# A change to a kernel

A Trainium2 kernel in raw Bass. Each change is traced through the code before it is run; then its result is given, and at the end why.

## The inputs

From the reference program:

~~~python
kernel_name = 'mk_lm_tower_d1_tok_ids768_r4_ff0b1b'
~~~

The reference program's inputs, by name, type and shape:

~~~text
x: int32 [8, 256]
L0_tok_emb: float32 [8000, 192]
L0_tok_Wq: float32 [192, 768]
L0_tok_bq: float32 [768]
L0_tok_Wk: float32 [192, 768]
L0_tok_bk: float32 [768]
L0_tok_Wv: float32 [192, 768]
L0_tok_bv: float32 [768]
L0_tok_Wo: float32 [768, 192]
L0_tok_bo: float32 [192]
L0_tok_W1: float32 [192, 768]
L0_tok_b1: float32 [768]
L0_tok_W2: float32 [768, 192]
L0_tok_b2: float32 [192]
L0_tok_ln1_w: float32 [256, 192]
L0_tok_ln1_b: float32 [256, 192]
L0_tok_ln2_w: float32 [256, 192]
L0_tok_ln2_b: float32 [256, 192]
L0_attn_qkv_w: float32 [576, 192]
L0_attn_qkv_b: float32 [576]
L0_attn_proj_w: float32 [192, 192]
L0_attn_proj_b: float32 [192]
L0_attn_q_norm_w: float32 [16]
L0_attn_k_norm_w: float32 [16]
L0_ffn_gamma_in: float32 [192]
L0_ffn_slots1: float32 [8, 16, 192]
L0_ffn_gamma2: float32 [8, 192]
L0_ffn_w_slot2: float32 [8, 192, 768]
L0_ffn_w1: float32 [8, 4, 192, 1024]
L0_ffn_b1: float32 [8, 4, 1024]
L0_ffn_w2: float32 [8, 4, 512, 192]
L0_ffn_b2: float32 [8, 4, 192]
~~~

## The kernel

This version passes the check below. Parts that the changes do not touch are left out, as marked.

~~~python
from contextlib import ExitStack
import numpy as np
import concourse.bass as bass
from concourse import mybir
ALU = mybir.AluOpType
ACT = mybir.ActivationFunctionType
AX = mybir.AxisListType
F32 = mybir.dt.float32
BF16 = mybir.dt.bfloat16
U32 = mybir.dt.uint32
P = 128
BATCH, SEQ, DIM = 8, 256, 192
# ... lines 13 to 17 left out
HC = TOK_HID // P
HEADS, HDIM = 12, 16
QUADS, QH = 3, 4
SUM = HDIM
GROUP = 64
GPS = SEQ // GROUP
# ... lines 24 to 26 left out
HID = 512
REST = DIM - P
BUFS = 8
# ... lines 30 to 32 left out
ROWS = 4
# ... lines 34 to 50 left out
class Shared:
    def __init__(self):
        self.t = {}
        self.own, self.before = [], []
# ... lines 55 to 57 left out
        self.before, self.before_scope = self.own, self.own_scope
        self.own, self.own_scope = [], ExitStack()
    def stage_semaphore(self, semaphore):
# ... lines 61 to 66 left out
def fold_weights(nc, g):
    g.next_stage()
    with ExitStack() as ctx:
        sb = lambda name, shape, dt=F32: ctx.enter_context(nc.sbuf_tensor(name, shape, dt))
        sem = lambda name: g.stage_semaphore(nc.semaphore(name))
# ... lines 72 to 76 left out
        w2 = sb("w2", [P, HC, DIM])
# ... lines 78 to 85 left out
        loaded_qk = sem("loaded_qk")
        loaded_v = sem("loaded_v")
        loaded_1 = sem("loaded_1")
        loaded_bias = sem("loaded_bias")
        loaded_slots = sem("loaded_slots")
        zeroed = sem("zeroed")
        row_set = sem("row_set")
        folded = sem("folded")
        slots_squared = sem("slots_squared")
        slots_logged = sem("slots_logged")
        slots_rooted = sem("slots_rooted")
        slots_normed = sem("slots_normed")
        slots_turned = sem("slots_turned")
        ident_zeroed = sem("ident_zeroed")
        masks_zeroed = sem("masks_zeroed")
# ... lines 101 to 144 left out
        def _(act):
            act.dma_start(wk_t[:, :, :], g.d["wk_t"]).then_inc(loaded_qk, 16)
            act.dma_start(wo[:, :, :], g.d["wo"]).then_inc(loaded_v, 16)
            act.dma_start(w2[:, :, :], g.d["w2"]).then_inc(loaded_1, 16)
# ... lines 149 to 160 left out
        def _(pe):
# ... lines 162 to 170 left out
            for n, (lhs, rhs, loaded) in enumerate(((wv_t, wo, loaded_v), (w1_t, w2, loaded_1))):
# ... lines 172 to 179 left out
                for c in range(2):
                    bank = g.ps[2 + 2 * n + c]
                    for j in range(HC):
                        last = nc.tensor.matmul(bank[0:AUG, 0:DIM], lhs[:, j, c * HALF:c * HALF + AUG],
                                                rhs[:, j, :], start=(j == 0), stop=(c == 0 and j == HC - 1))
                    if c == 1:
                        last = nc.tensor.matmul(bank[0:AUG, 0:DIM], last_row[:, :], tail_bias[:, n, :],
# ... lines 187 to 214 left out
def keep_busy(nc, g, bank, count):
    for _ in range(count):
        nc.tensor.matmul(g.ps[bank][:, 0:P], g.ident[:, :], g.ident[:, :], start=True, stop=True)
def token_mixer(nc, g):
    g.next_stage()
    with ExitStack() as ctx:
        def sb(name, shape, dt=F32):
            return [ctx.enter_context(nc.sbuf_tensor(f"{name}{s}", shape, dt)) for s in range(WIDE)]
        sem = lambda name: g.stage_semaphore(nc.semaphore(name))
# ... lines 224 to 226 left out
        value = sb("value", [P, TPS, DIM])
# ... lines 228 to 234 left out
        one = lambda name, shape: ctx.enter_context(nc.sbuf_tensor(name, shape, F32))
# ... lines 236 to 240 left out
        tok = {n: sem("tok_" + n) for n in (
            "placed", "turned", "turned_kept", "keys", "keys_kept", "values", "values_kept", "scores",
            "maxed", "exped", "inverted", "probs_turned", "probs_kept", "mixed", "added", "stats1",
            "stats2", "squared", "stats3", "stats_summed", "stats_kept", "var_ready", "logged", "rooted",
            "weighted", "normed", "fed", "gelued", "weight_made", "preset",
            "qk_preset", "zero_summed")}
        def at(i, s, per=1, n=1):
# ... lines 248 to 263 left out
        def _(pool):
# ... lines 265 to 289 left out
            def place(i):
                for s in range(WIDE):
                    pool.wait_ge(tok["added"], 3 * WIDE * (i - 1) + 2 * (s + 1))
                    nc.gpsimd.nop(nofuse=True)
                    nc.gpsimd.tensor_tensor(placed[s][:, :, :], g.h[:, ds(TPS * (WIDE * i + s), TPS), :],
                                            g.t["pos"], ALU.add).then_inc(tok["placed"], 1)
# ... lines 296 to 299 left out
        def _(pe):
            pe.wait_ge(g.consts_set, 2)
            def turn(i, ahead):
                for s in range(WIDE):
                    pe.wait_ge(tok["placed"], at(i, s))
                    if ahead:
                        pe.wait_ge(tok["gelued"], WIDE * (i - 1) + s + 1)
# ... lines 307 to 312 left out
            def body(i, more):
# ... lines 314 to 350 left out
                for s in range(WIDE):
                    pe.wait_ge(tok["probs_kept"], at(i, s))
                    for t in range(TPS):
                        for m in range(TPS):
                            last = nc.tensor.matmul(
                                g.ps[2 * s + 1][:, t * DIM:(t + 1) * DIM], prob_t[s][:, m, t * P:(t + 1) * P],
                                value[s][:, m, :], start=(m == 0), stop=(m == TPS - 1))
                    last.then_inc(tok["mixed"], 1)
# ... lines 359 to 388 left out
        def _(act):
            act.wait_ge(g.consts_set, 2)
            def turned_copy(i, s, which, bank):
                act.wait_ge(tok["turned"], nth(i, s, which))
                nc.scalar.copy(g.xt[s][0:HALF, :, :], g.ps[bank][0:HALF, :].rearrange("p (c n) -> p c n", c=2)
# ... lines 394 to 402 left out
            def body(i, more):
                for s in range(WIDE):
                    act.wait_ge(tok["values"], at(i, s))
                    nc.scalar.copy(value[s][:, :, :],
# ... lines 407 to 418 left out
                for s in range(WIDE):
                    act.wait_ge(tok["fed"], at(i, s))
                    nc.scalar.activation(f_out[s][:, :, :],
                                         g.ps[2 * s][:, 0:TPS * DIM].rearrange("p (t n) -> p t n", t=TPS),
                                         ACT.Gelu).then_inc(tok["gelued"], 1)
# ... lines 424 to 434 left out
        def _(dve):
            dve.wait_ge(g.gathered, 16 * TILES)
            dve.wait_ge(g.mixer_operands_loaded, 16 * len(MIXER_OPERANDS))
            def added(i, which, s):
                return 3 * WIDE * i + (2 * WIDE + s + 1 if which else 2 * (s + 1))
            def sums(s, added):
                dve.wait_ge(tok["added"], added)
                for t in range(TPS):
                    nc.vector.bn_stats(bn[s][:, t, :], y[s][:, t, :]).then_inc(tok["stats1"], 1)
            def stats(i, which):
# ... lines 445 to 452 left out
                nc.vector.tensor_tensor(stat[:, :, 1], stat[:, :, 1], mean_sq[:, :], ALU.add
                                        ).then_inc(tok["stats3"], 1)
            def norm(i, which, weight, bias, out):
# ... lines 456 to 465 left out
                for s in range(WIDE + 1):
# ... lines 467 to 472 left out
                    if s:
                        dve.wait_ge(tok["weighted"], nth(i, s - 1, which))
                        nc.vector.scalar_tensor_tensor(out=out(s - 1), in0=y[s - 1][:, :, :],
                                                       scalar=rstd[:, s - 1:s], in1=bias, op0=ALU.mult, op1=ALU.add
                                                       ).then_inc(tok["normed"], 1)
            for s in range(WIDE):
                nc.vector.tensor_tensor(placed[s][:, :, :], g.h[:, s * TPS:(s + 1) * TPS, :], g.t["pos"], ALU.add
                                        ).then_inc(tok["placed"], 1)
            with dve.Fori(0, BATCH // WIDE) as i:
# ... lines 482 to 486 left out
                for s in range(WIDE):
                    dve.wait_ge(tok["scores"], at(i, s))
                    nc.vector.tensor_reduce(neg_max[s][:, :],
                                            g.ps[2 * s + 1][:, :].rearrange("p (t n) -> p t n", t=TPS),
                                            AX.X, ALU.max, negate=True).then_inc(tok["maxed"], 1)
# ... lines 492 to 498 left out
                for s in range(WIDE):
                    if s:
                        sums(s - 1, added(i, 0, s - 1))
                    dve.wait_ge(tok["mixed"], at(i, s))
                    dve.wait_ge(tok["inverted"], at(i, s))
                    for t in range(TPS):
                        nc.vector.scalar_tensor_tensor(
                            out=y[s][:, t, :], in0=g.ps[2 * s + 1][:, t * DIM:(t + 1) * DIM],
                            scalar=inv_sum[s][:, t:t + 1], in1=placed[s][:, t, :], op0=ALU.mult, op1=ALU.add
                            ).then_inc(tok["added"], 1)
                sums(WIDE - 1, added(i, 0, WIDE - 1))
                stats(i, 0)
                norm(i, 0, g.t["ln_w1"], g.t["ln_b1"], lambda s: y[s][:, :, :])
                for s in range(WIDE):
                    dve.wait_ge(tok["gelued"], at(i, s))
                    nc.vector.tensor_tensor(y[s][:, :, :], y[s][:, :, :], f_out[s][:, :, :], ALU.add
                                            ).then_inc(tok["added"], 1)
                    if s:
                        sums(s - 1, added(i, 1, s - 1))
                sums(WIDE - 1, added(i, 1, WIDE - 1))
# ... lines 519 to 521 left out
def attention(nc, g):
    g.next_stage()
    QK = 2 * TPS * HEADS
    with ExitStack() as ctx:
        sb = lambda name, shape, dt=F32: ctx.enter_context(nc.sbuf_tensor(name, shape, dt))
        sem = lambda name: g.stage_semaphore(nc.semaphore("att_" + name))
# ... lines 528 to 543 left out
        mixed = sb("att_mixed", [P, TPS, HEADS, HDIM])
        mixed_t = g.xt[2]
        S = {n: sem(n) for n in (
# ... lines 547 to 549 left out
            "max_scored", "maxed", "max_turned", "max_kept", "scored", "half_exped", "exped", "mixed", "out_kept",
            "out_turned", "inverted", "divided", "mixed_turned", "mixed_kept", "projected", "added",
            "out_stats", "out_mean_var", "out_logged", "out_rooted", "out_centred", "tokens_made")}
        block = ctx.enter_context(nc.Block())
        MAXES, SCORES, OUT, FRONT = (0, 1), (2, 3), (4, 5), (6, 7)
        flat = lambda a, b: g.psum[:, a:b, :].rearrange("p b n -> p (b n)")
# ... lines 556 to 560 left out
        def quad_cols(n, t, w, quad):
            first = (2 * t + w) * HEADS + quad * QH
            return g.qk[n % 2][:, first:first + QH, :].rearrange("p h d -> p (h d)")
# ... lines 564 to 567 left out
        def _(pe):
# ... lines 569 to 580 left out
            def features(cols, half):
                for t in range(TPS):
                    if half:
                        rows = slice(t * GROUP, (t + 1) * GROUP)
                        last = nc.tensor.matmul(g.ps[FRONT[t]][:, 0:cols.stop - cols.start], x_t[rows, 1, :],
                                                g.t["qkv_w"][rows, 1, cols], start=False, stop=True)
# ... lines 587 to 590 left out
            def make_qk(n):
# ... lines 592 to 594 left out
                features(slice(0, 2 * DIM), half=False)
            def make_qk_rest(n):
                features(slice(0, 2 * DIM), half=True).then_inc(S["qk_made"], 1)
            def make_v(n):
                pe.wait_ge(S["qk_kept"], 2 * n + 2)
                features(slice(2 * DIM, 3 * DIM), half=False)
            def make_v_rest(n):
                features(slice(2 * DIM, 3 * DIM), half=True).then_inc(S["v_made"], 1)
# ... lines 603 to 619 left out
            def scores_and_maxima(score, best):
# ... lines 621 to 637 left out
                for half in range(TPS):
                    if best:
                        for hh in range(2):
                            row = 32 * (2 * bu + hh)
                            last_best = nc.tensor.matmul(
                                g.ps[MAXES[hh]][:, half * SEQ:(half + 1) * SEQ],
                                g.qk_t[bn_ % 2][row:row + HDIM, bq, 0, half * P:(half + 1) * P],
                                g.qk_t[bn_ % 2][row:row + HDIM, bq, 1, :], start=True, stop=True)
                    if score:
                        for hh in range(2):
                            row = 32 * (2 * u + hh)
                            last_score = nc.tensor.matmul(
                                g.ps[SCORES[hh]][:, half * SEQ:(half + 1) * SEQ],
                                g.qk_t[n % 2][row:row + HDIM + 1, q, 1, half * P:(half + 1) * P],
# ... lines 652 to 665 left out
            def mix(n, q):
# ... lines 667 to 671 left out
                if q == 2 and n:
                    pe.wait_ge(S["added"], n)
                bank = g.ps[OUT[q // 2]]
                for m in range(TPS):
                    for j in range(QH):
                        last = nc.tensor.matmul(
                            bank[32 * j:32 * j + 32, (q % 2) * SEQ:(q % 2 + 1) * SEQ],
                            val[n % 2][:, m, QH * q + j, :], prob[j // 2][:, j % 2, m, :],
                            start=(m == 0), stop=(m == TPS - 1))
                last.then_inc(S["mixed"], 1)
# ... lines 682 to 688 left out
            def turn_mixed(n):
                pe.wait_ge(S["divided"], n + 1)
                flat_mixed = mixed[:, :, :, :].rearrange("p t h d -> p t (h d)")
# ... lines 692 to 706 left out
            def warm(n, first, last):
                if n == 0 and first:
                    keep_busy(nc, g, OUT[1], first)
# ... lines 710 to 787 left out
        def _(act):
# ... lines 789 to 816 left out
            def keep_v(n):
                act.wait_ge(S["v_made"], n + 1)
                nc.scalar.copy(val[n % 2][:, :, :, 0:HDIM],
                               g.psum[:, FRONT[0]:FRONT[1] + 1, 0:DIM].rearrange("p t (h d) -> p t h d", d=HDIM)
# ... lines 821 to 825 left out
            def expo(n, q, u):
                act.wait_ge(S["scored"], 2 * (QUADS * n + q) + u + 1)
                if n or q:
                    act.wait_ge(S["mixed"], QUADS * n + q)
# ... lines 830 to 836 left out
            def keep_out(n):
                act.wait_ge(S["mixed"], QUADS * n + QUADS)
# ... lines 839 to 844 left out
            def root_out(n):
                cols = slice(n * TPS, (n + 1) * TPS)
# ... lines 847 to 899 left out
        def _(dve):
# ... lines 901 to 916 left out
            def sum_squares(n):
# ... lines 918 to 920 left out
                nc.vector.tensor_reduce(ss[:, :], sq[:, :, :].rearrange("p t (g d) -> p (t g) d", d=HDIM),
                                        AX.X, ALU.add).then_inc(S["summed"], 1)
# ... lines 923 to 939 left out
            def row_max(n, q, u):
                dve.wait_ge(S["max_scored"], 2 * (QUADS * n + q) + u + 1)
                first = QH * q + 2 * u
                to = g.qk[n % 2][:, :, HDIM].rearrange("p (t w h) -> p w h t", t=TPS, w=2)[:, 0, first:first + 2, :]
                nc.vector.tensor_reduce(to, flat(MAXES[0], MAXES[1] + 1).rearrange("p (h t n) -> p h t n", h=2, n=SEQ),
                                        AX.X, ALU.max, negate=True).then_inc(S["maxed"], 1)
# ... lines 946 to 948 left out
            def divide(n):
                by_head = g.psum[:, OUT[0]:OUT[1] + 1, 0:QUADS * P].rearrange("p t (h c) -> p t h c", c=32)
# ... lines 951 to 957 left out
                nc.vector.tensor_tensor(mixed[:, :, :, :], by_head[:, :, :, 0:HDIM],
                                        inv[:, :, :].unsqueeze(3).broadcast_to((P, TPS, HEADS, HDIM)), ALU.mult
                                        ).then_inc(S["divided"], 1)
            def add(n):
                dve.wait_ge(S["projected"], n + 1)
                state = g.h[:, TPS * n:TPS * (n + 1), :]
                nc.vector.tensor_tensor(state, state,
                                        g.ps[OUT[1]][:, 0:TPS * DIM].rearrange("p (t d) -> p t d", t=TPS), ALU.add
                                        ).then_inc(S["added"], 1)
            def out_stats(n):
                dve.wait_ge(S["added"], n + 1)
# ... lines 969 to 974 left out
            def body(n):
# ... lines 976 to 996 left out
                if prev:
                    add(n - 1)
# ... lines 999 to 1010 left out
            add(BATCH - 1)
# ... lines 1012 to 1048 left out
def first_slots(nc, g):
    g.next_stage()
    with ExitStack() as ctx:
        def sb(name, shape, count):
            return [ctx.enter_context(nc.sbuf_tensor(f"fs_{name}{s}", shape, F32)) for s in range(count)]
        sem = lambda name: g.stage_semaphore(nc.semaphore("fs_" + name))
        one = lambda name, shape: ctx.enter_context(nc.sbuf_tensor("fs_" + name, shape, F32))
# ... lines 1056 to 1071 left out
        S = {n: sem(n) for n in (
            "centred", "weighted", "turned", "kept", "logits",
# ... lines 1074 to 1079 left out
        FEATS = lambda t: slice(1 + t * DIM, 1 + (t + 1) * DIM)
        AND_ONE = lambda t: slice(t * (DIM + 1), (t + 1) * (DIM + 1))
        def slots_of(gr):
            t = gr // 2
            first = t * (DIM + 1) + 1 - t
            return g.ps[SLOTS[gr % 2]][:, first:first + DIM]
        def chunks(t):
            return ((slice(0, P), 2 * t), (slice(0, REST) if t == 0 else slice(REST, P), 1))
        block = ctx.enter_context(nc.Block())
        @block.tensor
        def _(pe):
            def turn(n):
                if n >= NX:
                    pe.wait_ge(S["weighted"], n - NX + 1)
                if n in (1, 2):
                    pe.wait_ge(S["kept"], n)
# ... lines 1096 to 1101 left out
            def logits(n):
                pe.wait_ge(S["kept"], n + 1)
                if n >= 2:
                    pe.wait_ge(S["comb_exped"], TPS * (n - 1))
                for part in range(2):
                    for to_slots in (True, False):
                        for t in range(TPS):
                            rows, c = chunks(t)[part]
                            of_x, of_phi = x_t[n % 2][rows, c, :], g.phi_t[rows, c, :]
                            lhs, rhs = (of_phi, of_x) if to_slots else (of_x, of_phi)
                            first = 0 if to_slots else P
                            last = nc.tensor.matmul(g.ps[LOGITS(n)[t]][:, first:first + P], lhs, rhs,
                                                    start=(part == 0 and to_slots), stop=(part == 1),
                                                    skip_group_check=True)
                last.then_inc(S["logits"], 1)
            def turn_comb(n):
                pe.wait_ge(S["combined"], n + 1)
                pe.wait_ge(S["kept"], min(n + 4, BATCH))
# ... lines 1120 to 1123 left out
            def turn_disp(n):
                pe.wait_ge(S["disp_exped"], GPS * (n + 1))
                pe.wait_ge(S["kept"], min(n + 3, BATCH))
# ... lines 1127 to 1132 left out
            def make_slots(n):
# ... lines 1134 to 1136 left out
                for t in range(TPS):
                    for half in range(2):
                        rows = slice(GROUP * half, GROUP * (half + 1))
                        last = nc.tensor.matmul(g.ps[SLOTS[half]][:, AND_ONE(t)], disp[n % 2][rows, t, :],
                                                x[n % NX][rows, AND_ONE(t)], start=True, stop=True)
# ... lines 1142 to 1151 left out
            def turn_means(n):
                pe.wait_ge(S["mean_rows_kept"], n + 1)
                for c in range(2):
                    last = nc.tensor.transpose(g.ps[MEANS][:, 2 * P + c * P:2 * P + (c + 1) * P],
                                               mean_rows[n % 2][:, c * REST:c * REST + P], g.ident[:, :])
# ... lines 1157 to 1183 left out
        def _(act):
            act.wait_ge(g.consts_set, 2)
            def keep(n):
                act.wait_ge(S["turned"], n + 1)
                if n >= 2:
                    act.wait_ge(S["logits"], n - 1)
                nc.scalar.copy(x_t[n % 2][:, :, :], g.ps[TURN][:, 0:3 * P].rearrange("p (c n) -> p c n", c=3)
                               ).then_inc(S["kept"], 1)
            def disp_exp(n):
# ... lines 1193 to 1195 left out
                for gr in range(GPS):
                    t, half = gr // 2, gr % 2
                    nc.scalar.activation(disp_t[n % 2][:, gr * GROUP:(gr + 1) * GROUP],
                                         g.ps[LOGITS(n)[t]][:, half * GROUP:(half + 1) * GROUP], ACT.Exp,
                                         bias=neg_slot[:, n, t, half:half + 1]).then_inc(S["disp_exped"], 1)
# ... lines 1201 to 1227 left out
            keep(0)
            keep(1)
            for n in range(BATCH + 2):
                if n < BATCH:
                    disp_exp(n)
                if n + 2 < BATCH:
                    keep(n + 2)
# ... lines 1235 to 1242 left out
        def _(dve):
            def maxima(n):
                dve.wait_ge(S["logits"], n + 1)
                both = g.psum[:, LOGITS(n)[0]:LOGITS(n)[1] + 1, :]
                nc.vector.tensor_reduce(neg_slot[:, n, :, :], both[:, :, 0:P].rearrange("p t (h n) -> p t h n", h=2),
                                        AX.X, ALU.max, negate=True).then_inc(S["maxed"], 1)
                nc.vector.tensor_reduce(neg_tok[:, n, :], both[:, :, P:2 * P],
                                        AX.X, ALU.max, negate=True).then_inc(S["maxed"], 1)
# ... lines 1251 to 1269 left out
            def keep_means(n):
                dve.wait_ge(S["means_turned"], n + 1)
                for c, to, of in ((0, slice(0, P), slice(0, P)), (1, slice(REST, P), slice(REST, P)),
                                  (1, slice(0, REST), slice(REST, P))):
# ... lines 1274 to 1325 left out
def load_expert(sp, g, n):
    b = n % BUFS
    sp.dma_start(g.w1[b][:, :], g.d["w1"][n // E2, n % E2]).then_inc(g.w1_loaded[b], 16)
    sp.dma_start(g.w2[b][:, :, :], g.d["w2e"][n // E2, n % E2]).then_inc(g.w2_loaded[b], 16)
def second_slots(nc, g):
    g.next_stage()
    with ExitStack() as ctx:
        def sb(name, shape, count):
            return [ctx.enter_context(nc.sbuf_tensor(f"ss_{name}{s}", shape, F32)) for s in range(count)]
        sem = lambda name: g.stage_semaphore(nc.semaphore("ss_" + name))
        one = lambda name: ctx.enter_context(nc.sbuf_tensor("ss_" + name, [P, E1, E2], F32))
# ... lines 1337 to 1339 left out
        S = {n: sem(n) for n in ("made", "squared", "logged", "rooted", "normed", "turned", "kept_v", "kept_s")}
# ... lines 1341 to 1343 left out
        def parts(k, c):
            cols = slice(k * E2 * MEAN, (k + 1) * E2 * MEAN)
            for part, to, of, odd in ((0, slice(0, P), slice(0, P), 0),
                                      (1, slice(REST, P), slice(0, REST), 1)) if c == 0 else (
                                     (2, slice(0, P), slice(0, P), 1), (1, slice(0, REST), slice(REST, P), 0)):
                yield (g.se2_t[to, part, :, cols].rearrange("p q (e m) -> p e q m", e=E2),
# ... lines 1350 to 1352 left out
        def _(sp):
            for k in range(SLOT_BUFS, E1):
                sp.wait_ge(S["made"], k - SLOT_BUFS + 1)
# ... lines 1356 to 1358 left out
        def _(pe):
            def make(k):
# ... lines 1361 to 1368 left out
                for b, part in ((0, slice(0, REST)), (1, slice(REST, P))):
                    last = nc.tensor.matmul(g.ps[MADE(k) + b][:, 0:COLS], means[part, 1, :],
                                            weight[part, 2 * COLS:3 * COLS], start=False, stop=True)
                last.then_inc(S["made"], 1)
            def turn(k):
# ... lines 1374 to 1376 left out
                for c in range(2):
                    for e in range(E2):
                        last = nc.tensor.transpose(g.ps[TURN[c]][:, e * P:(e + 1) * P],
                                                   se[k % 2][:, e, c * REST:c * REST + P], g.ident[:, :])
# ... lines 1381 to 1390 left out
        def _(act):
            def root(k):
                act.wait_ge(S["made"], k + 1)
# ... lines 1394 to 1402 left out
            def keep(k):
                act.wait_ge(S["turned"], k + 1)
                for out, of in parts(k, 1):
                    nc.scalar.copy(out, of).then_inc(S["kept_s"], 1)
            for k in range(E1 + 2):
                if k < E1:
                    root(k)
                if k >= 2:
                    keep(k - 2)
        @block.vector
        def _(dve):
            def norm(k):
# ... lines 1415 to 1417 left out
                nc.vector.tensor_tensor(
                    se[k % 2][:, :, :].rearrange("p (b e) d -> p b e d", b=2),
                    g.psum[:, MADE(k):MADE(k) + 2, 0:COLS].rearrange("p b (e d) -> p b e d", e=2),
                    factor[:, k, :].rearrange("p (b e) -> p b e", b=2).unsqueeze(3).broadcast_to((P, 2, 2, DIM)),
                    ALU.mult).then_inc(S["normed"], 1)
            def keep(k):
                dve.wait_ge(S["turned"], k + 1)
                for out, of in parts(k, 0):
                    nc.vector.tensor_copy(out, of).then_inc(S["kept_v"], 1)
            for k in range(E1 + 1):
                if k < E1:
                    norm(k)
                if k >= 1:
                    keep(k - 1)
def second_dispatch(nc, g):
    g.next_stage()
    with ExitStack() as ctx:
        def sb(name, shape, dt=F32):
            return [ctx.enter_context(nc.sbuf_tensor(f"sd_{name}{s}", shape, dt)) for s in range(W)]
        sem = lambda name: g.stage_semaphore(nc.semaphore("sd_" + name))
        one = lambda name: ctx.enter_context(nc.sbuf_tensor("sd_" + name, [P, BATCH, GPS], F32))
# ... lines 1439 to 1446 left out
        S = {n: sem(n) for n in (
# ... lines 1448 to 1452 left out
        cols4 = lambda bank: bank.rearrange("p (g n) -> p g n", g=GPS)
# ... lines 1454 to 1458 left out
        def _(pe):
            def turn_yn(n):
# ... lines 1461 to 1463 left out
                for q in range(PAIRS):
                    for c in range(3):
                        first = (3 * q + c) * P
                        last = nc.tensor.transpose(g.ps[TURN[q]][:, c * P:(c + 1) * P], flat[:, first:first + P],
                                                   g.ident[:, :])
                last.then_inc(S["yn_turned"], 1)
            def make_logits(n):
# ... lines 1471 to 1473 left out
                for q in range(PAIRS):
                    for odd in range(2):
                        nc.tensor.matmul(g.ps[LOGITS[odd]][:, q * P:(q + 1) * P], yn_t[n % W][:, q, 2 * odd, :],
                                         g.se2_t[:, 2 * odd, n * PAIRS + q, :], start=(q == 0), stop=False,
                                         skip_group_check=True)
                for q in range(PAIRS):
                    for odd, part in ((0, slice(0, REST)), (1, slice(REST, P))):
                        last = nc.tensor.matmul(g.ps[LOGITS[odd]][:, q * P:(q + 1) * P], yn_t[n % W][part, q, 1, :],
                                                g.se2_t[part, 1, n * PAIRS + q, :], start=False, stop=True,
                                                skip_group_check=True)
# ... lines 1484 to 1506 left out
            def make_inputs(n):
# ... lines 1508 to 1513 left out
                for gr in range(GPS):
                    for rows in (slice(0, REST), slice(REST, P)):
                        last = nc.tensor.matmul(g.ps[INPUTS[1]][rows, gr * P:(gr + 1) * P],
# ... lines 1517 to 1538 left out
        def inputs(n, c):
            out = g.slots2_t[:, c, :, :, n * GPS:(n + 1) * GPS]
# ... lines 1541 to 1577 left out
                if n + 1 < BATCH:
                    keep_yn(n + 1)
                row_exp(n)
                col_exp(n)
                if n:
                    keep_inputs(n - 1)
            keep_disp(BATCH - 1)
            keep_inputs(BATCH - 1)
        @block.vector
        def _(dve):
            def keep_yn(n):
                dve.wait_ge(S["yn_turned"], n + 1)
                if n >= W:
                    dve.wait_ge(S["logits_made"], n - W + 1)
                nc.vector.tensor_copy(yn_t[n % W][:, 1, :, :], g.ps[TURN[1]][:, 0:3 * P].rearrange("p (c n) -> p c n", c=3)).then_inc(S["yn_kept_v"], 1)
            def mask(n):
                dve.wait_ge(S["logits_made"], n + 1)
                if n >= W:
                    dve.wait_ge(S["row_exped"], GPS * (n - W + 1))
                    dve.wait_ge(S["logits_turned"], n - W + 1)
                nc.vector.tensor_tensor(logits[n % W][:, :, :].rearrange("p (q o) n -> p o q n", o=2),
                                        g.psum[:, LOGITS[0]:LOGITS[1] + 1, 0:PAIRS * P].rearrange(
                                            "p o (q n) -> p o q n", q=PAIRS),
                                        g.block_mask[:, :].unsqueeze(1).unsqueeze(1).broadcast_to((P, 2, PAIRS, P)),
                                        ALU.add
                                        ).then_inc(S["masked"], 1)
                dve.wait_ge(S["masked"], n + 1)
                nc.vector.tensor_reduce(neg_row[:, n, :], logits[n % W][:, :, :], AX.X, ALU.max, negate=True
                                        ).then_inc(S["row_maxed"], 1)
            def col_max(n):
                dve.wait_ge(S["logits_turned"], n + 1)
                nc.vector.tensor_reduce(neg_col[:, n, :], cols4(g.ps[SHARED]), AX.X, ALU.max, negate=True
                                        ).then_inc(S["col_maxed"], 1)
            def invert_row(n):
                dve.wait_ge(S["row_exped"], GPS * (n + 1))
                nc.vector.reciprocal(inv_row[:, n, :], sum_row[:, n, :]).then_inc(S["row_inverted"], 1)
            def dispatch(n):
                dve.wait_ge(S["col_exped"], GPS * (n + 1))
                nc.vector.reciprocal(inv_col[:, n, :], sum_col[:, n, :]).then_inc(S["col_inverted"], 1)
                dve.wait_ge(S["col_inverted"], n + 1)
                nc.vector.tensor_tensor(disp_t[n % W][:, :, :], disp_t[n % W][:, :, :],
                                        inv_col[:, n, :].unsqueeze(2).broadcast_to((P, GPS, P)), ALU.mult
                                        ).then_inc(S["dispatched"], 1)
            def keep_inputs(n):
                dve.wait_ge(S["inputs_made"], n + 1)
                out, of = inputs(n, 0)
                nc.vector.tensor_copy(out, of).then_inc(S["inputs_kept_v"], 1)
            def keep_weights(n):
                dve.wait_ge(S["weights_made"], n + 1)
                nc.vector.tensor_copy(g.mix_t[:, n * SEQ:(n + 1) * SEQ], g.ps[WEIGHTS][:, 0:SEQ]
                                      ).then_inc(S["weights_kept"], 1)
            keep_yn(0)
            for n in range(BATCH):
                mask(n)
                if n + 1 < BATCH:
                    keep_yn(n + 1)
                col_max(n)
                invert_row(n)
                if n:
                    keep_inputs(n - 1)
                dispatch(n)
                keep_weights(n)
            keep_inputs(BATCH - 1)
        @block.gpsimd
        def _(pool):
            for n in range(BATCH):
                pool.wait_ge(S["row_inverted"], n + 1)
                part = g.comb_t[:, n * SEQ:(n + 1) * SEQ].rearrange("p (g n) -> p g n", g=GPS)
                nc.gpsimd.tensor_tensor(part, part, inv_row[:, n, :].unsqueeze(2).broadcast_to((P, GPS, GROUP)),
                                        ALU.mult).then_inc(S["comb_scaled"], 1)
def experts(nc, g):
    g.next_stage()
    HB = HID // P
    N = E1 * E2
    with ExitStack() as ctx:
        def sb(name, shape, dt=F32):
            return [ctx.enter_context(nc.sbuf_tensor(f"ex_{name}{u}", shape, dt)) for u in range(2)]
        sem = lambda name: g.stage_semaphore(nc.semaphore("ex_" + name))
        gelu = sb("gelu", [P, HID])
        act_t = sb("act_t", [P, HID])
        rows = [ctx.enter_context(nc.sbuf_tensor(f"ex_rows{u}", [P, DIM], F32)) for u in range(ROWS)]
        g.w1 += [ctx.enter_context(nc.sbuf_tensor(f"w1_{b}", [P, 3 * HID], F32)) for b in range(EARLY, BUFS)]
        g.w2 += [ctx.enter_context(nc.sbuf_tensor(f"w2_{b}", [P, HID // P, DIM], F32)) for b in range(EARLY, BUFS)]
# ... lines 1661 to 1672 stand in the diff
                if n + 1 < N:
                    early(n + 1)
                late(n)
        def move_rows(eng, n, members):
            for m in members:
                eng.dma_start(g.yn[n * MEAN + m:n * MEAN + m + 1, :, :],
                              rows[n % ROWS][m * NGROUPS:(m + 1) * NGROUPS, :]).then_inc(moved, 16)
        @block.sync
        def _(sp):
            for n in range(EARLY, BUFS):
                load_expert(sp, g, n)
            g.clear_before(sp)
            for n in range(BUFS, N):
                sp.wait_ge(S["made"], n - BUFS + 1)
                load_expert(sp, g, n)
            for n in range(LAST, N):
                sp.wait_ge(S["kept"], n + 1)
                move_rows(sp, n, range(0, MEAN // 2))
            for count, n in enumerate(by_bank):
                sp.wait_ge(S["added"], count + 1)
                sp.dma_start(g.out[:, n * TPS:(n + 1) * TPS, :], g.h[:, n * TPS:(n + 1) * TPS, :]).then_inc(stored, 16)
            sp.wait_ge(stored, 16 * BATCH)
        @block.tensor
        def _(pe):
            def hidden(n):
                e = n % BUFS
                x = g.slots2_t[:, :, n, :, :].rearrange("p c m g -> p c (m g)")
                pe.wait_ge(g.w1_loaded[e], 16 * (n // BUFS + 1))
# ... lines 1701 to 1717 stand in the diff
                pe.wait_ge(S["acted"], HB * (n + 1))
                pe.wait_ge(g.w2_loaded[e], 16 * (n // BUFS + 1))
# ... lines 1720 to 1727 stand in the diff
                    r0, t = GROUP * (gr % 2), gr // 2
                    cols = slice(n * SEQ + gr * GROUP, n * SEQ + (gr + 1) * GROUP)
                    last = nc.tensor.matmul(g.ps[n][r0:r0 + GROUP, t * DIM:(t + 1) * DIM], g.mix_t[:, cols], moving(gr),
                                            start=(first and t == 0), stop=not first, skip_group_check=True)
# ... lines 1732 to 1743 stand in the diff
                mix(n, lambda gr: g.t["b2"], True)
            pe.wait_ge(gathered, 16 * (E1 - 1))
            pe.wait_ge(moved, 16 * MEAN * E2)
            for n in by_bank:
                mix(n, lambda gr: g.yn[:, n * GPS + gr, :], False).then_inc(S["mixed"], 1)
        @block.scalar
        def _(act):
            def gate(n):
                act.wait_ge(S["hidden"], n + 1)
                if n >= 2:
                    act.wait_ge(S["acted"], HB * (n - 1))
                for j in range(HB):
                    nc.scalar.activation(gelu[n % 2][:, j * P:(j + 1) * P], gate_bank(n)[:, j * P:(j + 1) * P],
                                         ACT.Gelu_apprx_tanh, bias=g.t["b1"][:, n, HB + j:HB + j + 1]
                                         ).then_inc(S["gelued"], 1)
            def store(n):
                act.wait_ge(S["kept"], n + 1)
                if n >= LAST:
                    move_rows(act, n, range(MEAN // 2, MEAN))
                else:
                    act.dma_start(g.scratch[n // E2, n % E2], rows[n % ROWS][:, :]).then_inc(written[n % ROWS], 16)
            pipeline(gate, store)
        @block.vector
        def _(dve):
            def activate(n):
                if n >= 2:
                    dve.wait_ge(S["made"], n - 1)
                for j in range(HB):
                    dve.wait_ge(S["gelued"], HB * n + j + 1)
                    nc.vector.scalar_tensor_tensor(
                        out=act_t[n % 2][:, j * P:(j + 1) * P], in0=value_bank(n)[:, j * P:(j + 1) * P],
                        scalar=g.t["b1"][:, n, j:j + 1], in1=gelu[n % 2][:, j * P:(j + 1) * P],
                        op0=ALU.add, op1=ALU.mult).then_inc(S["acted"], 1)
            def keep(n):
# ... lines 1778 to 1784 stand in the diff
                state = g.h[:, n * TPS:(n + 1) * TPS, :]
                nc.vector.tensor_tensor(state, state, g.ps[n][:, 0:TPS * DIM].rearrange("p (t d) -> p t d", t=TPS),
                                        ALU.add).then_inc(S["added"], 1)
        @block.gpsimd
        def _(pool):
            for k in range(E1 - 1):
                for u in range(ROWS):
                    pool.wait_ge(written[u], 16 * (k + 1))
                pool.dma_start(g.yn[k * S1:(k + 1) * S1, :, :],
                               g.scratch[k].rearrange("e (m g) d -> (e m) g d", m=MEAN)).then_inc(gathered, 16)
            pool.wait_ge(gathered, 16 * (E1 - 1))
def tower(nc, d, out):
    g = Shared()
    g.d, g.out = d, out
    with ExitStack() as ctx:
        sb = lambda name, shape, dt=F32: ctx.enter_context(nc.sbuf_tensor(name, shape, dt))
        sem = lambda name: ctx.enter_context(nc.semaphore(name))
        g.psum = ctx.enter_context(nc.psum_tensor("banks", [P, 8, 512], F32))
        g.ps = [g.psum[:, n, :] for n in range(8)]
        g.h = sb("h", [P, TILES, DIM])
        g.ident = sb("ident", [P, P])
        g.average = sb("average", [P, P // MEAN])
        g.block_mask = sb("block_mask", [P, P])
        g.eps5, g.eps6, g.rms_eps, g.eps_norms, g.eps_dim = (
            sb(name, [P, 1]) for name in ("eps5", "eps6", "rms_eps", "eps_norms", "eps_dim"))
        g.phi_t = sb("phi_t", [P, 3, P])
        g.centred = [sb(f"centred{s}", [P, TPS, DIM]) for s in range(2)]
        g.tokens = [sb(f"tokens{s}", [P, TPS * (DIM + 1)]) for s in range(NX)]
        g.out_mv, g.out_factor = sb("out_mv", [P, TILES, 2]), sb("out_factor", [P, TILES])
        g.w1 = [sb(f"w1_{b}", [P, 3 * HID]) for b in range(EARLY)]
        g.w2 = [sb(f"w2_{b}", [P, HID // P, DIM]) for b in range(EARLY)]
        g.w1_loaded = [sem(f"w1_loaded{b}") for b in range(BUFS)]
        g.w2_loaded = [sem(f"w2_loaded{b}") for b in range(BUFS)]
        g.scratch = nc.dram_tensor("rows_scratch", (E1, E2, P, DIM), F32, kind="Internal").ap()
        g.mixer_operands_loaded = sem("mixer_operands_loaded")
        g.ids_loaded, g.gathered, g.operands_loaded = sem("ids_loaded"), sem("gathered"), sem("operands_loaded")
        g.ident_made, g.masks_made, g.consts_set = sem("ident_made"), sem("masks_made"), sem("consts_set")
        g.qkv_bias_set = sem("qkv_bias_set")
        g.folds_ready, g.ones_set = sem("folds_ready"), sem("ones_set")
        def operands(scope, names):
            for n in names:
                g.t[n] = scope.enter_context(nc.sbuf_tensor(n + "_sb", list(d[n].shape), F32))[
                    tuple(slice(None) for _ in d[n].shape)]
        operands(ctx, MOE_OPERANDS)
        with ExitStack() as front:
            fsb = lambda name, shape, dt=F32: front.enter_context(nc.sbuf_tensor(name, shape, dt))
            for name, cols in zip(BIASED_OPERANDS, (DIM,)):
                g.t[name] = fsb(name + "_sb", [AUG, 2, cols])
            operands(front, MIXER_OPERANDS)
            operands(front, FRONT_OPERANDS)
            g.ids = fsb("ids", [P, TILES], U32)
            g.mean_all = fsb("mean_all", [P, P])
            g.xt = [fsb(f"xt{s}", [AUG, 2, SEQ]) for s in range(WIDE)]
            g.qk_fold = fsb("qk_fold", [AUG, 2, DIM + 1])
            g.vo_fold = fsb("vo_fold", [AUG, 2, DIM])
            g.mlp_fold = fsb("mlp_fold", [AUG, 2, DIM])
            g.qk = [fsb(f"qk{s}", [P, 2 * TPS * HEADS, 32]) for s in range(2)]
            g.qk_t = [fsb(f"qk_t{s}", [P, QUADS, 2, SEQ]) for s in range(2)]
            g.val = [fsb(f"val{s}", [P, TPS, HEADS, 32]) for s in range(2)]
            g.qk_weight = fsb("qk_weight", [P, HDIM])
            fold_weights(nc, g)
            token_mixer(nc, g)
            attention(nc, g)
        g.yn = sb("yn_all", [P, NGROUPS, DIM])
        g.w_slot2 = [sb(f"w_slot2_{s}", [P, 3 * E2 * DIM // 2]) for s in range(SLOT_BUFS)]
        g.w_slot2_loaded = [sem(f"w_slot2_loaded{s}") for s in range(SLOT_BUFS)]
        g.comb_t = sb("comb_t", [P, BATCH * SEQ])
        g.means_t = sb("means_t", [P, 2, E1, NGROUPS, MEAN])
        first_slots(nc, g)
        g.slots2_t = sb("slots2_t", [P, 2, E1 * E2, MEAN, NGROUPS])
        g.mix_t = sb("mix_t", [P, BATCH * SEQ])
        with ExitStack() as second:
            g.se2_t = second.enter_context(nc.sbuf_tensor("se2_t", [P, 3, NGROUPS // 2, P], F32))
            second_slots(nc, g)
            second_dispatch(nc, g)
        experts(nc, g)
def layouts(inputs):
    f = lambda n: np.asarray(inputs[n])
    cat, c = np.concatenate, np.ascontiguousarray
    def halves(w):
        return c(w.reshape(2, HALF, -1).transpose(1, 0, 2))
    def hidden(w, b):
        return c(cat([w, b[None]], 0).T.reshape(HC, P, DIM + 1).transpose(1, 0, 2))
# ... lines 1868 to 1871 left out
    w1 = f("L0_ffn_w1")
    ws = f("L0_ffn_w_slot2")
    wq = f("L0_attn_qkv_w").T
    d = {
        "ids": c(f("x").reshape(TILES, P).T).view(np.uint32),
        "emb": c(f("L0_tok_emb")),
        "wq_t": hidden(f("L0_tok_Wq"), f("L0_tok_bq")),
        "wk_t": hidden(f("L0_tok_Wk"), f("L0_tok_bk")),
        "wv_t": hidden(f("L0_tok_Wv"), f("L0_tok_bv")),
        "w1_t": hidden(f("L0_tok_W1"), f("L0_tok_b1")),
        "wo": hid_rows(f("L0_tok_Wo")),
        "w2": hid_rows(f("L0_tok_W2")),
# ... lines 1884 to 1887 left out
        "qkv_w": c(np.stack([wq[:P], cat([wq[P:], wq[:REST]], 0), wq[REST:]], 1)),
# ... lines 1889 to 1896 left out
        "w1": c(cat([w1[:, :, :P, :], cat([w1[:, :, P:, HID:], w1[:, :, P:, :HID]], 2)], 3)),
        "b1": c(f("L0_ffn_b1").reshape(E1 * E2, 2 * HID // P, P).transpose(2, 0, 1)),
        "w2e": c(f("L0_ffn_w2").reshape(E1, E2, HID // P, P, DIM).transpose(0, 1, 3, 2, 4)),
# ... lines 1900 to 1913 left out
~~~

## The check

Each version is built for the chip and then run in the instruction-level simulator with its race detector on. The run must end, and the outputs must be finite and agree with the reference within bounds. A version can fail by a data race, a semaphore race, a deadlock, NaN or inf, wrong values, a read of memory that it has not written, or a refusal by the build. The simulator fills memory that was never written with NaN and refuses most reads of bytes that still belong to an earlier tile. The race detector takes semaphore waits and drains, with what follows from them, as order. Queue order serves between TensorE's matmuls and transposes, except in the row-tile case below; on another engine it does not order a compute instruction's write after an earlier compute instruction's read, whatever the distance. It also counts as data races, when nothing orders them, two engines on one PSUM bank and 32-partition quadrant, reads included; two matmuls from different row tiles of one tiling mode into one bank and quadrant; and two Pool instructions in which different Q7 cores both read or both write the same 16 partitions, the cores being counted from each operand's start partition. A wait on an engine's compute instruction covers its earlier compute instructions. Most reads of SBUF or PSUM bytes last written under another tensor's name are refused, padding included.

## Change 1, to the kernel above

~~~diff
--- before.py
+++ after.py
@@ -1661,12 +1661,12 @@
         S = {n: sem(n) for n in ("hidden", "gelued", "acted", "made", "kept", "mixed", "added")}
         moved, stored = sem("moved"), sem("stored")
         LAST = N - E2
-        by_bank = (3, 7, 0, 1, 2, 4, 5, 6)
+        by_bank = tuple(range(BATCH))
         written = [sem(f"written{u}") for u in range(ROWS)]
         gathered = sem("gathered")
         block = ctx.enter_context(nc.Block())
         gate_bank, value_bank, out_bank = (lambda n: g.ps[4 * (n % 2)], lambda n: g.ps[4 * (n % 2) + 1],
-                                           lambda n: g.ps[4 * (n % 2) + 2])
+                                           lambda n, half: g.ps[4 * (n % 2) + 2 + half])
         def pipeline(early, late):
             early(0)
             for n in range(N):
@@ -1701,17 +1701,20 @@
                 if n >= 2:
                     pe.wait_ge(S["gelued"], HB * (n - 1))
                     pe.wait_ge(S["acted"], HB * (n - 1))
-                for bank, first in ((gate_bank(n), HID), (value_bank(n), 0)):
-                    for j in range(HB):
-                        nc.tensor.matmul(bank[:, j * P:(j + 1) * P],
-                                         g.w1[e][:, first + j * P:first + (j + 1) * P], x[:, 0, :],
-                                         start=(j == 0), stop=False, skip_group_check=True)
+                gate, value = gate_bank(n), value_bank(n)
+                def product(bank, half, chunk, first, j, start, stop):
+                    rows = slice(half * REST, (half + 1) * REST)
+                    return nc.tensor.matmul(bank[:, j * P:(j + 1) * P], g.w1[e][rows, first + j * P:first + (j + 1) * P],
+                                            x[rows, chunk, :], start=start, stop=stop, skip_group_check=True)
                 for j in range(HB):
-                    for bank, part in ((gate_bank(n), slice(0, REST)), (value_bank(n), slice(REST, P))):
-                        last = nc.tensor.matmul(bank[:, j * P:(j + 1) * P],
-                                                g.w1[e][part, 2 * HID + j * P:2 * HID + (j + 1) * P],
-                                                x[part, 1, :], start=False, stop=True,
-                                                skip_group_check=True)
+                    product(gate, 0, 0, HID, j, j == 0, False)
+                    product(value, 1, 0, 0, j, j == 0, False)
+                for j in range(HB):
+                    product(gate, 0, 1, 2 * HID, j, False, False)
+                    product(value, 1, 1, 2 * HID, j, False, False)
+                for j in range(HB):
+                    product(gate, 1, 0, HID, j, False, True)
+                    last = product(value, 0, 0, 0, j, False, True)
                 last.then_inc(S["hidden"], 1)
             def output(n):
                 e = n % BUFS
@@ -1720,8 +1723,10 @@
                 if n >= 2:
                     pe.wait_ge(S["kept"], n - 1)
                 for j in range(HB):
-                    last = nc.tensor.matmul(out_bank(n)[:, 0:DIM], act_t[n % 2][:, j * P:(j + 1) * P],
-                                            g.w2[e][:, j, :], start=(j == 0), stop=(j == HB - 1))
+                    for half in range(2):
+                        rows = slice(half * REST, (half + 1) * REST)
+                        last = nc.tensor.matmul(out_bank(n, half)[:, 0:DIM], act_t[n % 2][rows, j * P:(j + 1) * P],
+                                                g.w2[e][rows, j, :], start=(j == 0), stop=(j == HB - 1))
                 last.then_inc(S["made"], 1)
             def mix(n, moving, first):
                 for gr in range(GPS):
@@ -1732,12 +1737,12 @@
                 return last
             pipeline(hidden, output)
             for n in by_bank:
-                if n in (0, 1):
+                if n == 0:
                     pe.wait_ge(S["gelued"], HB * (N - 1))
                     pe.wait_ge(S["acted"], HB * (N - 1))
                 if n == 2:
                     pe.wait_ge(S["kept"], N - 1)
-                if n in (4, 5):
+                if n == 4:
                     pe.wait_ge(S["acted"], HB * N)
                 if n == 6:
                     pe.wait_ge(S["kept"], N)
@@ -1778,7 +1783,10 @@
                 dve.wait_ge(S["made"], n + 1)
                 if n >= ROWS:
                     dve.wait_ge(written[n % ROWS], 16 * (n // ROWS))
-                nc.vector.tensor_copy(rows[n % ROWS][:, :], out_bank(n)[:, 0:DIM]).then_inc(S["kept"], 1)
+                first = 4 * (n % 2) + 2
+                nc.vector.tensor_reduce(rows[n % ROWS][:, :],
+                                        g.psum[:, first:first + 2, 0:DIM].rearrange("p b d -> p d b"),
+                                        AX.X, ALU.add).then_inc(S["kept"], 1)
             pipeline(activate, keep)
             for count, n in enumerate(by_bank):
                 dve.wait_ge(S["mixed"], count + 1)
~~~

### Trace

1. The diff, hunk by hunk.
 - `by_bank` goes from `(3, 7, 0, 1, 2, 4, 5, 6)` to 0..7. It sets the order of the closing mixes, adds and stores.
 - `out_bank` takes a `half`, so the outputs occupy banks 2 and 3 (n even) or 6 and 7 (n odd), not just 2 or 6.
 - `hidden`: K=128 plus K=64 matmuls become only K=64 matmuls through `product(bank, half, chunk, first, j, start, stop)`, on gate bank 0 or 4 and value bank 1 or 5.
 - `output`: each j becomes two K=64 matmuls, one per half, each into its own bank.
 - The waits before the closing mixes: `n in (0, 1)` becomes `n == 0`, and `n in (4, 5)` becomes `n == 4`.
 - `keep`: `tensor_copy` becomes a `tensor_reduce` add over two banks.

2. Does `hidden` still compute the whole contraction? REST = 192 - 128 = 64, so half 0 is rows 0..63 and half 1 is rows 64..127. In `layouts`, columns 0..1023 of `w1` hold features 0..127. Columns 1024..1535 hold the last 64 features: gate weights (`HID:`) in rows 0..63, value weights (`:HID`) in rows 64..127. The former code read `x[part, 1, :]` on either half in just that pairing.
 Gate now takes (half 0, chunk 0, HID), (half 0, chunk 1, 2*HID) and (half 1, chunk 0, HID). Value takes (1, 0, 0), (1, 1, 2*HID) and (0, 0, 0). Each is 64+64+64 = 192 features, once each, so the arithmetic is complete.

3. Flags. For gate, `start` is true only at j=0 of the first loop, value likewise. The start clears the bits of the whole bank; columns j=1..3 find clear bits and overwrite, and the second and third loops add. Taken in issue order, the sums are right. `last` is the final value matmul, and a wait on it covers the earlier TensorE instructions.

4. Which row tiles write which bank in `hidden(0)`? The matmuls in issue order, tile 0 being rows 0..63 and tile 64 being rows 64..127:
 - first loop, j=0..3: gate (bank 0) from tile 0, value (bank 1) from tile 64;
 - second loop, j=0..3: gate (bank 0) from tile 0, value (bank 1) from tile 64;
 - third loop, j=0..3: gate (bank 0) from tile 64, value (bank 1) from tile 0.
 Each neighbouring pair uses two banks. Across the seam, however, bank 0 is written from tile 0 in the second loop and from tile 64 in the third, and bank 1 the other way round. All have K=64 and all write `bank[:, j*P:(j+1)*P]`, that is 128 partitions and every quadrant, hence one tiling mode.

5. Does anything order the two tiles at that seam? Between `product(value, 1, 1, 2 * HID, j, False, False)` at j=3 and `product(gate, 1, 0, HID, j, False, True)` at j=0 there is no `wait_ge`, no drain and no semaphore increment. The only increment is `last.then_inc(S["hidden"], 1)` after everything. No K=128 matmul stands between them either. What remains is queue order, which the check accepts between TensorE instructions except across row tiles of one tiling mode.
 The Trainium skill's PSUM page says that different row tiles may not access one bank at the same time and that software must synchronise them; it reports a collision error or silently wrong sums. Its TensorE page does state that matmuls start and complete in program order, yet it also shows different row tiles overlapping within about 4 ns, so the start of one does not await the end of the other.
 The intervening tile-64 value matmul at j=3 does place gate's tile-64 matmul behind it in its own tile, but that is no order against gate's tile-0 matmul at j=3 under the stated rule. The bytes also coincide: column block j of bank 0 is accumulated by both tiles. This is an unordered pair, present in `hidden(0)` itself and in every later trip.

6. Was it so before? The former K=128 matmuls filled both banks first, then gate took only tile 0 and value only tile 64. No bank saw two row tiles of the 64-row mode. The change introduces the pair.

7. `output`. Bank 2 gets only half 0, bank 3 only half 1, for n even; banks 6 and 7 for n odd. `start=(j == 0)` in each bank begins its own group. The tiles keep to separate banks, so the question of step 5 does not arise here. Reuse at n=2: `pe.wait_ge(S["kept"], n - 1)` is kept ≥ 1, so `keep(0)` has read banks 2 and 3.

8. `keep`. `g.psum[:, first:first + 2, 0:DIM].rearrange("p b d -> p d b")` has shape (128, 192, 2) and reduces to (128, 192), a single PSUM input and an SBUF fp32 output. `dve.wait_ge(S["made"], n + 1)` covers both banks, since `last` is the half-1 matmul at j=3 and waits cover earlier ones. The `written` wait on `rows` stays where it was.

9. Closing mixes, N even (banks 0..3 belong to N-2, 4..7 to N-1, as `gate_bank(n)` uses n % 2).
 - n=0 waits for gelued and acted of HB*(N-1), which frees banks 0 and 1, so n=1 inherits it.
 - n=2 waits for kept ≥ N-1, freeing 2 and 3.
 - n=4 waits for acted ≥ HB*N; each act waits for its gelu, so 4 and 5 are free.
 - n=6 waits for kept ≥ N, freeing 6 and 7.
 Removing 1 and 5 from the conditions is covered by the ascending order. The adds and stores walk the same tuple, so their counts agree. N's constants are among omitted lines; the existing waits already treat N-1 as the odd one.

10. Weighing. Algebra, flags, outputs, reduction and tail waits hold up. The fault is in `hidden`: gate and value banks are each accumulated from two row tiles of one mode with only queue order at the seam. It occurs on the first expert and does not depend on timing luck for a detector that looks for order. The forecast is a data race on PSUM banks 0 and 1 between tile-0 and tile-64 matmuls. The remaining doubt is whether the detector credits the in-order path through the neighbouring matmul.

Verdict before the run: it fails with a data race (chance of passing: 8 in 100).

### Result

The version failed with a data race.

~~~text
PsumBankConflict: PSUM bank conflict (core 0): PE WRITE(banks) and the earlier PE WRITE(banks) both use PSUM bank 0, partitions 0-31, and nothing orders them: the earlier instruction is PE instruction #2010 and engine PE is only synchronized with PE instructions through #1995. PSUM collision: two Tensor Engine matmuls from different row tiles (stationary operands at SBUF partitions 0 and 64, tiling mode 64x128) write the same PSUM bank quadrant (partitions 0-127 and 0-127) without ordering. The PE array runs different row tiles of one tiling mode concurrently; on trn2 this is NRT error 1004 (PSUM_COLLISION) at 4 or more fp32 columns per matmul and silently wrong sums at 1-2 columns.
Prior Instruction I-5477 :  PE Matmult out=[dt.float32@banks_set+384:[[4096, 128], [1, 128]]] in=[dt.float32@slots2_t_set+4096:[[8192, 64], [1, 128]], dt.float32@w1_0_set+1408:[[1536, 64], [1, 128]]] start_tensor_calc=False stop_tensor_calc=False tile_size=(64, 128) tile_position=(0, 0) 
Current Instruction I-5479 :  PE Matmult out=[dt.float32@banks_set:[[4096, 128], [1, 128]]] in=[dt.float32@slots2_t_set+524288:[[8192, 64], [1, 128]], dt.float32@w1_0_set+98816:[[1536, 64], [1, 128]]] start_tensor_calc=False stop_tensor_calc=True tile_size=(64, 128) tile_position=(64, 0) 
~~~

## Trying a fix

Steps 4 and 5 found it: I-5477 is gate's j=3 matmul of the second loop (bank 0, tile 0), I-5479 the third loop's j=0 from tile 64. PE is synchronized only through #1995, before #2010. One completion wait at the seam must order both banks.

~~~diff
--- before.py
+++ after.py
@@ -1659,5 +1659,5 @@
         g.w1 += [ctx.enter_context(nc.sbuf_tensor(f"w1_{b}", [P, 3 * HID], F32)) for b in range(EARLY, BUFS)]
         g.w2 += [ctx.enter_context(nc.sbuf_tensor(f"w2_{b}", [P, HID // P, DIM], F32)) for b in range(EARLY, BUFS)]
-        S = {n: sem(n) for n in ("hidden", "gelued", "acted", "made", "kept", "mixed", "added")}
+        S = {n: sem(n) for n in ("crossed", "hidden", "gelued", "acted", "made", "kept", "mixed", "added")}
         moved, stored = sem("moved"), sem("stored")
         LAST = N - E2
@@ -1712,5 +1712,7 @@
                 for j in range(HB):
                     product(gate, 0, 1, 2 * HID, j, False, False)
-                    product(value, 1, 1, 2 * HID, j, False, False)
+                    last = product(value, 1, 1, 2 * HID, j, False, False)
+                last.then_inc(S["crossed"], 1)
+                pe.wait_ge(S["crossed"], n + 1)
                 for j in range(HB):
                     product(gate, 1, 0, HID, j, False, True)
~~~

The increment sits on the second loop's last value matmul, so the wait covers every earlier write to both banks before the tiles swap. One increment per expert matches n + 1, and no later increment can precede the wait. Reuse of a bank by expert n + 2 is already ordered through gelued and acted. The new risks are one more stage semaphore and a fault hidden in the new outputs or closing mixes; both look small. Chance of passing: 90 in 100.

The patched version passed the check.

The run confirms that the completion wait orders the tile change, and no second fault showed; the patched version was not run on a chip. This cures the fault, since the order is real. The matmuls on either side of the seam can no longer overlap, once per expert, while the row tiling inside each loop stays. The printed `output` loop needs no like mend, as each of its banks takes one row tile.

## Why change 1 failed

The check's rule decides the case: queue order serves between TensorE instructions except across row tiles of one tiling mode, and the rule goes by bank and quadrant, so different columns do not help. Before the change, each bank took 128-row matmuls and then one 64-row tile only, so queue order served.

The Trainium skill's PSUM page measured error 1004 for such writes at four or more fp32 columns; these write 128. The rule therefore guards against a real error on the chip. Whether this pair overlaps in time, with a bank 1 matmul issued between them, was not run.

The trace in hindsight. Steps 4 and 5 decided it: they name the seam, both banks, both tiles and the missing wait. The doubt in step 10, whether the detector credits the path through the neighbouring tile-64 matmul, is settled: it does not. Bank 1's mirrored pair is likely equally unordered in the failing version, but the message names only bank 0; the wait in the patched version covers both. Steps 7 to 9 are consistent with the pass, since the patched version leaves the outputs, the reduction and the tail waits as the change wrote them. Step 9 leans on an N whose constants are left out.

To carry over. When a matmul is split over row tiles, list for each PSUM bank and 32-partition quadrant the row tiles of one tiling mode that write it; where a second tile enters, look for a completion wait or a drain that orders the two, since queue order does not serve there.
